# A change to a kernel

A Trainium2 kernel in raw Bass. Each change is traced through the code before it is run; then its result is given, and at the end why.

## The inputs

From the reference program:

~~~python
kernel_name = 'mk_vit_tower_d1_tok_img256_r4_a5154c'
~~~

The reference program's inputs, by name, type and shape:

~~~text
x: float32 [16, 1, 224, 224]
L0_tok_pe_w: float32 [64, 1, 4, 4]
L0_tok_pe_b: float32 [64]
L0_tok_pe_ng: float32 [64]
L0_tok_pe_nb: float32 [64]
L0_tok_n1g: float32 [2, 64]
L0_tok_n1b: float32 [2, 64]
L0_tok_qkv_w: float32 [2, 192, 64]
L0_tok_qkv_b: float32 [2, 192]
L0_tok_rpb: float32 [2, 169, 8]
L0_tok_proj_w: float32 [2, 64, 64]
L0_tok_proj_b: float32 [2, 64]
L0_tok_n2g: float32 [2, 64]
L0_tok_n2b: float32 [2, 64]
L0_tok_w1: float32 [2, 256, 64]
L0_tok_b1: float32 [2, 256]
L0_tok_w2: float32 [2, 64, 256]
L0_tok_b2: float32 [2, 64]
L0_attn_W_fused: float32 [195, 64]
L0_attn_W0: float32 [64, 256]
L0_attn_W1: float32 [256, 64]
L0_attn_P0: float32 [64, 256]
L0_attn_P1: float32 [256, 64]
L0_ffn_gate_w: float32 [64, 8]
L0_ffn_gate_b: float32 [8]
L0_ffn_w1: float32 [8, 64, 256]
L0_ffn_b1: float32 [8, 256]
L0_ffn_w2: float32 [8, 256, 64]
L0_ffn_b2: float32 [8, 64]
~~~

## The kernel

This version passes the check below. Parts that the changes do not touch are left out, as marked.

~~~python
from contextlib import ExitStack
import concourse.bass as bass
from concourse import mybir
F32 = mybir.dt.float32
I32 = mybir.dt.int32
ALU = mybir.AluOpType
ACT = mybir.ActivationFunctionType
AX = mybir.AxisListType
B = 16
C = 64
WS = 7
NW = 8
# ... lines 13 to 20 left out
P = 128
# ... lines 22 to 24 left out
HV = HD + 1
F = 4 * C
# ... lines 27 to 29 left out
CH = 16
CHUNKS = T // CH
QKV3 = 3 * C + 3
FS = P // B
FI = F // FS
# ... lines 35 to 37 left out
TILES = 4
SIZE = TILES * P
SETS = TOKENS // SIZE
# ... lines 41 to 46 left out
class Steps:
    def __init__(self, sem, per):
        self.sem, self.per, self.base, self.n = sem, per, 0, 0
    def start(self, group, done=0):
        self.base, self.n = group * self.per, done
    def did(self, instruction):
        instruction.then_inc(self.sem, 1)
        self.n += 1
    def wait(self, engine):
        engine.wait_ge(self.sem, self.base + self.n)
    def end(self):
        assert self.n == self.per, (self.n, self.per)
class Group:
    def __init__(self, half, odd):
        self.half, self.odd, self.g = half, odd, half * 2 + odd
    def on(self, by):
        return Group(self.half + (self.odd + by) // 2, (self.odd + by) % 2)
# ... lines 64 to 67 left out
def after(engine, sem, value):
    if not isinstance(value, int) or value > 0:
        engine.wait_ge(sem, value)
def settle(engine):
    engine.nop(nofuse=True)
def ones_row(ap):
    return ap[C:C + 1]
def tokens(ap, half):
    return ap.rearrange("(p w) t c -> w t p c", w=2)[half]
def swin_block(nc, k, V, src, dst):
    with ExitStack() as ctx:
        def sb(name, shape, dt=F32):
            return ctx.enter_context(nc.sbuf_tensor(f"{name}_{k}", shape, dt))
        def sem(name):
            return ctx.enter_context(nc.semaphore(f"{name}_{k}"))
# ... lines 83 to 122 left out
        for name in ("pe", "ln1", "ln2"):
            norms[name] = dict(
# ... lines 125 to 128 left out
                chain=Steps(sem(f"{name}_chain"), 9 if name == "pe" else 7), rstd_ready=sem(f"{name}_rstd"))
# ... lines 130 to 148 left out
        def fill_bias():
            first = k_rows[HALF:HALF + N, 0, 0, :, :]
            for u in range(2):
                for w in range(NW):
                    for low, rows in enumerate((k_rows, low_k_rows)[:k + 1]):
                        kind = 2 * low + (w == NW - 1)
                        out = rows[HALF:HALF + N, u, w, :, :]
                        if k and kind:
                            m = masks[HALF:HALF + N, kind - 1, :].unsqueeze(1).broadcast_to([N, NH, N])
                            nc.vector.tensor_tensor(out, first, m, ALU.add)
                        elif (u, w) != (0, 0):
                            nc.vector.tensor_copy(out, first)
        with nc.Block() as block:
            n_loads = 12 if k else 15
            @block.sync
            def _(sp):
# ... lines 165 to 172 left out
                load(b_down[:, :], V["b2"][k:k + 1, :].broadcast_to([P, C]))
# ... lines 174 to 180 left out
                if k == 0:
                    load(w_pe[0:PIX, :], V["pe_t"][:, :])
                    load(w_pe[PIX:PIX + 1, :], V["pe_b"].rearrange("(a c) -> a c", a=1))
                    load(pe_gain[:, :], V["pe_ng"].rearrange("(a c) -> a c", a=1).broadcast_to([P, C]))
                    sp.dma_start(pe_shift[:, :], V["pe_nb"].rearrange("(a c) -> a c", a=1).broadcast_to([P, C])).then_inc(loaded, 16)
                sp.wait_ge(prep_act, 1)
                for w in range(1):
                    for rq in range(WS):
                        for h in range(NH):
                            base = V["rpb_t"][k, h, :]
                            row0 = HALF + rq * WS
                            src_ap = bass.AP(tensor=base.tensor, offset=base.offset + 13 * rq,
# ... lines 193 to 218 left out
            def _(dve):
# ... lines 220 to 245 left out
                nc.vector.tensor_tensor(folded[:, 0:3 * C], ps_a[0:1, 0:3 * C], bias_in[:, 0:3 * C], ALU.add).then_inc(prep, 1)
                nc.vector.tensor_tensor(folded[:, 3 * C:], ps_c[0:1, 0:F], bias_in[:, 3 * C:], ALU.add).then_inc(prep, 1)
# ... lines 248 to 259 left out
        def norm_stats(eng, name, group, x):
# ... lines 261 to 263 left out
            c.did(nc.vector.tensor_reduce(T["s"][:, :], x, AX.X, ALU.add))
# ... lines 265 to 267 left out
            c.did(nc.vector.tensor_tensor(T["xc"][:, :, :], x, T["m"][:, :].unsqueeze(2).broadcast_to([P, PAIRS, C]), ALU.subtract))
# ... lines 269 to 271 left out
            c.did(nc.vector.tensor_reduce(T["ss"][:, :], T["sq"][:, :, :], AX.X, ALU.add))
            c.wait(eng)
            c.did(nc.vector.tensor_scalar(T["var"][:, :], T["ss"][:, :], 1.0 / C, EPS, ALU.mult, ALU.add))
        def norm_apply(eng, name, group, affine=False):
# ... lines 276 to 280 left out
            c.did(nc.vector.tensor_tensor(out, T["xc"][:, :, :], T["rstd"][:, :].unsqueeze(2).broadcast_to([P, PAIRS, C]), ALU.mult))
            if affine:
                c.wait(eng)
                c.did(nc.vector.tensor_tensor(out, out, pe_gain[:, :].unsqueeze(1).broadcast_to([P, PAIRS, C]), ALU.mult))
# ... lines 285 to 287 left out
                c.did(nc.vector.tensor_tensor(xa[:, group.odd, :, :], out, pe_shift[:, :].unsqueeze(1).broadcast_to([P, PAIRS, C]), ALU.add))
            c.end()
        def rsqrt(eng, name, g):
            T = norms[name]
            eng.wait_ge(T["chain"].sem, g * T["chain"].per + 6)
            nc.gpsimd.tensor_tensor(T["rstd"][:, :], T["var"][:, :], neghalf[:, :], ALU.pow).then_inc(T["rstd_ready"], 1)
        PE_N, LN_N = norms["pe"]["chain"].per, 7
        def x_present(eng, group):
            if k == 0:
                eng.wait_ge(norms["pe"]["chain"].sem, group.g * PE_N + PE_N)
            else:
                eng.wait_ge(x_in[group.odd], group.half * 32 + 32)
        def rows_of(group):
            return low_k_rows if k and group.low else k_rows
        def sync_load(sp, group):
            g, u = group.g, group.odd
            if k == 0:
                after(sp, xp_psum, g - 1)
                sp.dma_start(patches[0:PIX, u, :, 0:N],
                             src[:, bass.ds(g, 1), :, :].rearrange("x g w t -> x (g w) t")).then_inc(x_in[u], 16)
            else:
                after(sp, norms["ln1"]["chain"].sem, (g - 2) * LN_N + LN_N)
                settle(sp)
                after(sp, xr_ready, g - 1)
                for half in range(2):
                    sp.dma_start(xa[HALF * half:HALF * half + N, u, :, :],
                                 tokens(src[bass.ds(g, 1)].rearrange("g w t c -> (g w) t c"), half)).then_inc(x_in[u], 16)
        def sync_store(sp, group):
            g, u = group.g, group.odd
            sp.wait_ge(out_ready, g + 1)
            for half in range(2):
                sp.dma_start(tokens(dst[bass.ds(g, 1)].rearrange("g w t c -> (g w) t c"), half),
                             xo[HALF * half:HALF * half + N, u, :, :]).then_inc(stored[u], 16)
        def pe_patch(pe, group):
            g, u = group.g, group.odd
            pe.wait_ge(x_in[u], group.half * 16 + 16)
            after(pe, v_ready, g - 1)
            if isinstance(g, int) and g == 1:
# ... lines 326 to 330 left out
        def pe_transpose(pe, out, x):
            settle(pe)
# ... lines 333 to 335 left out
        def pe_xt(pe, group):
# ... lines 337 to 339 left out
            if k == 0 and not (isinstance(g, int) and g + 1 >= GROUPS):
# ... lines 341 to 351 left out
        def pe_scores(pe, group, p):
# ... lines 353 to 358 left out
            for half in range(2):
                w = 2 * p + half
                i = nc.tensor.matmul(ps_s[p % 2][HALF * half:HALF * half + HALF, 0:KEYS],
# ... lines 362 to 373 left out
        def pe_pv(pe, group, p):
# ... lines 375 to 379 left out
            for half in range(2):
                for hp in range(NH // 2):
                    at = (p * 4 + hp) * 2 * HV
                    i = nc.tensor.matmul(ps_o[HALF * half:HALF * half + HALF, at:at + 2 * HV],
                                         probs_t[:, p % 2, hp, HALF * half:HALF * half + HALF],
                                         v_blk[:, u, 2 * p + half, hp, :], start=True, stop=True)
# ... lines 386 to 401 left out
        def pe_up(pe, group):
            pe.wait_ge(xt2_ready, group.g + 1)
            after(pe, out_ready, group.g)
            for f, bank in enumerate((ps_c, ps_d)):
# ... lines 406 to 444 left out
        def act_gelu(act, group):
            g = group.g
            after(act, y_psum, g)
            for f, bank in enumerate((ps_c, ps_d)):
# ... lines 449 to 459 left out
        def dve_shift(dve, group, p):
# ... lines 461 to 463 left out
            nc.vector.tensor_reduce(row_max[:, p % 2, :], s, AX.X, ALU.max).then_inc(max_ready, 1)
            after(dve, p_psum, g * 4 + (p - 1))
            dve.wait_ge(max_ready, g * 4 + (p + 1))
            nc.vector.tensor_tensor(probs[:, p % 2, :, 0:N], s, row_max[:, p % 2, :].unsqueeze(2).broadcast_to([P, NH, N]),
                                    ALU.subtract).then_inc(shifted, 1)
        def dve_v(dve, group):
# ... lines 470 to 474 left out
            for half in range(2):
                rows = v[HALF * half:HALF * half + HALF]
                nc.vector.tensor_copy(blk[0:HALF, half, :, :, 0:HD], rows[:, :, 0:NH:2, :])
                i = nc.vector.tensor_copy(blk[HALF:P, half, :, :, HV:HV + HD], rows[:, :, 1:NH:2, :])
            i.then_inc(v_ready, 1)
        def dve_oa(dve, group):
# ... lines 481 to 483 left out
            nc.vector.reciprocal(rec[:, :].unsqueeze(2), o[:, :, HD:HV]).then_inc(rec_ready, 1)
            dve.wait_ge(rec_ready, g + 1)
            after(dve, ot_psum, g)
            nc.vector.tensor_tensor(oa[:, :, :].rearrange("p a (h d) -> p (a h) d", d=HD), o[:, :, 0:HD],
                                    rec[:, :].unsqueeze(2).broadcast_to([P, PAIRS * NH, HD]), ALU.mult).then_inc(oa_ready, 1)
        def dve_x1(dve, group):
# ... lines 490 to 493 left out
            nc.vector.tensor_tensor(x1[:, u, :, :], xr[:, u, :, :], ps_d[:, 0:PAIRS * C].rearrange("p (a c) -> p a c", a=PAIRS),
                                    ALU.add).then_inc(x1_ready, 1)
# ... lines 496 to 500 left out
        def dve_out(dve, group):
            g, u = group.g, group.odd
            dve.wait_ge(y_psum, g + 1)
            after(dve, stored[u], group.half * 32)
            dve.wait_ge(x1b_ready, g + 1)
            nc.vector.tensor_tensor(xo[:, u, :, :], x1b[:, u, :, :], ps_c[:, 0:PAIRS * C].rearrange("p (a c) -> p a c", a=PAIRS),
                                    ALU.add).then_inc(out_ready, 1)
        def pool_residual(pool, group):
            x_present(pool, group)
            after(pool, x1_ready, group.g - 1)
            settle(pool)
            nc.gpsimd.tensor_copy(xr[:, group.odd, :, :], xa[:, group.odd, :, :]).then_inc(xr_ready, 1)
        def pool_x1b(pool, group):
# ... lines 514 to 516 left out
            settle(pool)
            nc.gpsimd.tensor_tensor(x1b[:, u, :, :], x1[:, u, :, :],
                                    b_down[:, :].unsqueeze(1).broadcast_to([P, PAIRS, C]), ALU.add).then_inc(x1b_ready, 1)
        def pool_keys(pool, group, part):
            g, u = group.g, group.odd
            if part == 0:
                pool.wait_ge(qk_ready, g * 2 + 2)
                after(pool, s_psum, g * 4 - 4)
                settle(pool)
            windows = slice(part * NW // 2, (part + 1) * NW // 2)
# ... lines 527 to 531 left out
        def steps(eng, step):
            def one(group, low):
                def do(piece, by, *rest):
                    other = group.on(by)
                    if isinstance(other.g, int):
# ... lines 537 to 543 left out
            def run(first, last, low=False):
                with eng.Fori(first // 2, last // 2) as i:
                    one(Group(i, 0), low)
                    one(Group(i, 1), low)
            def peel(first, last):
                for g in range(first, last):
# ... lines 550 to 642 left out
                    do(rstd("ln2"), -1)
                    do(pool_residual, 1)
                    if k == 0:
                        do(rstd("pe"), 3)
                    do(pool_x1b, -1)
                steps(pool, step)
def fast_weights(nc, V, x, scratch):
    with ExitStack() as ctx:
        def sb(name, shape, dt=F32):
            return ctx.enter_context(nc.sbuf_tensor("f_" + name, shape, dt))
        def sem(name):
            return ctx.enter_context(nc.semaphore("f_" + name))
        ps_t, ps_p0, ps_p1, ps_pred, ps_out, ps_flag = [
            ctx.enter_context(nc.psum_tensor(f"f_bank{i}", [P, 512], F32)) for i in range(6)]
        ps_p = [ps_p0, ps_p1]
        w_f = sb("w_f", [C, QKV3])
        ident = sb("ident", [P, P])
        same_image = sb("same_image", [P, P])
        ones = sb("ones", [P, P])
        neghalf = sb("neghalf", [P, 4])
        st = [sb(n, [P, FI, C]) for n in ("s0", "m0", "s1", "m1")]
        s0, m0, s1, m1 = st
        wp = sb("wp", [P, 2, FI, C])
        xs = sb("xs", [P, 2, C])
        xc = sb("xc", [P, 2, C])
        sq = sb("sq", [P, 2, 2 * C])
        small = sb("small", [P, 8, 4])
        xn = sb("xn", [P, 2, C])
        xnt = sb("xnt", [C, 2 * P])
        sg = sb("sg", [P, 2, QKV3])
        pr = sb("pr", [P, 2, QKV3])
        rows = sb("rows", [P, CH, QKV3])
        res = sb("res", [P, CH, C])
# ... lines 676 to 681 stand in the diff
        h, sig, act_, om, ds, da, dhs, h2, sig2, a2 = [sb(n, [P, FI]) for n in
                                                    ("h", "sig", "act", "om", "ds", "da", "dhs", "h2", "sig2", "a2")]
        pred, dp, dps, o_row = [sb(n, [P, C]) for n in ("pred", "dp", "dps", "o_row")]
        nz = sb("nz", [P, 8])
        flag = sb("flag", [P, 1], I32)
        loaded, prep, flag_ready = sem("loaded"), sem("prep"), sem("flag_ready")
        x_in, rows_in, kept, saved = sem("x_in"), sem("rows_in"), sem("kept"), sem("saved")
# ... lines 689 to 697 stand in the diff
        flag_psum, now_ready = sem("flag_psum"), sem("now_ready")
        flag_step = Steps(sem("flag_step"), 6)
        with nc.Block() as block:
            @block.sync
            def _(sp):
                sp.dma_start(w_f[:, :], V["w_fused_t"]).then_inc(loaded, 16)
                for j, (a, b) in enumerate((("W0_t", "P0_t"), ("W1", "P1"))):
                    for t, n in ((st[2 * j], a), (wp[:, j], b)):
                        src = V[n].rearrange("(s f) c -> s (f c)", s=FS).unsqueeze(0).broadcast_to([B, FS, FI * C])
                        sp.dma_start(t[:, :, :].rearrange("p f c -> p (f c)") , src).then_inc(loaded, 16)
            @block.gpsimd
            def _(pool):
                nc.gpsimd.memset(ident[:, :], 0.0).then_inc(prep, 1)
                nc.gpsimd.memset(same_image[:, :], 1.0).then_inc(prep, 1)
                nc.gpsimd.memset(neghalf[:, :], -0.5).then_inc(prep, 1)
                nc.gpsimd.memset(ones[:, :], 1.0).then_inc(prep, 1)
                pool.wait_ge(prep, 4)
                nc.gpsimd.affine_select(out=ident[:, :], in_=ident[:, :], compare_op=ALU.not_equal, fill=1.0,
                                        base=0, pattern=[[-1, P]], channel_multiplier=1).then_inc(prep, 1)
                blocks = same_image[:, :].rearrange("p (b s) -> p b s", s=FS)
                nc.gpsimd.affine_select(out=blocks, in_=blocks, compare_op=ALU.is_ge, fill=0.0, base=0,
                                        pattern=[[-FS, B], [0, FS]], channel_multiplier=1).then_inc(prep, 1)
                pool.wait_ge(prep, 6)
                nc.gpsimd.affine_select(out=blocks, in_=blocks, compare_op=ALU.is_ge, fill=0.0, base=FS - 1,
                                        pattern=[[FS, B], [0, FS]], channel_multiplier=-1).then_inc(prep, 1)
# ... lines 723 to 729 stand in the diff
                nc.vector.tensor_tensor(s1[:, :, :], s1[:, :, :], wp[:, 1], ALU.add)
        def chunks(eng, chunk, skipped=None):
            with eng.Fori(0, CHUNKS) as i:
                eng.wait_ge(flag_ready, i + 1)
                settle(eng)
                live = eng.value_load(flag[0:1, 0:1], min_val=0, max_val=P)
                with eng.If(live > 0):
                    chunk(eng, i)
                with eng.Else():
                    if skipped:
                        skipped(eng)
                    else:
                        eng.nop()
        def in_chunk(eng, i, step):
            def pair(t):
                for u in range(2):
                    step(i * CH + (t + u), t + u, u)
            pair(0)
            settle(eng)
            with eng.Fori(1, CH // 2 - 1) as half:
# ... lines 750 to 761 stand in the diff
                def chunk(sp, i):
                    at = i * CH
                    for j in range(2):
                        sp.dma_start(xs[:, j, :], x[:, bass.ds(at + 8 * j, 8), :]).then_inc(x_in, 16)
                    sp.wait_ge(row_ready, i + 1)
                    for j in range(2):
                        sp.dma_start(scratch[:, 8 * j:8 * j + 8, :], pr[:, j, :]).then_inc(kept, 16)
                    sp.wait_ge(kept, i * 32 + 32)
                    sp.dma_start(rows[:, :, :].rearrange("p t c -> p (t c)"),
# ... lines 771 to 777 stand in the diff
                    settle(sp)
                chunks(sp, chunk)
            @block.tensor
            def _(pe):
                def chunk(pe, i):
                    pe.wait_ge(pre.sem, i * pre.per + 7)
                    settle(pe)
                    for j in range(2):
                        nc.tensor.transpose(ps_t[0:C, j * P:(j + 1) * P], xn[:, j, :], ident[:, :]).then_inc(xt_psum, 1)
                    pe.wait_ge(xt_ready, i + 1)
                    settle(pe)
                    for j in range(2):
# ... lines 790 to 803 stand in the diff
                    nc.tensor.matmul(ps_flag[:, 0:1], ones[:, :], nz[:, 4:5], start=True, stop=True).then_inc(flag_psum, 1)
                chunks(pe, chunk)
            @block.scalar
            def _(act):
                def chunk(act, i):
                    act.wait_ge(xt_psum, i * 2 + 2)
                    nc.scalar.copy(xnt[:, :], ps_t[0:C, 0:2 * P]).then_inc(xt_ready, 1)
                    act.wait_ge(p_psum, i * 2 + 2)
                    for j in range(2):
                        nc.scalar.activation(sg[:, j, 0:3 * C], ps_p[j][:, 0:3 * C], ACT.Sigmoid).then_inc(sg_ready, 1)
                        nc.scalar.activation(pr[:, j, 3 * C:3 * C + 1], ps_p[j][:, 3 * C:3 * C + 1], ACT.Sigmoid, scale=-1.0).then_inc(sg_ready, 1)
                        nc.scalar.activation(pr[:, j, 3 * C + 1:QKV3], ps_p[j][:, 3 * C + 1:QKV3], ACT.Sigmoid).then_inc(sg_ready, 1)
                    act.wait_ge(rows_in, i * 32 + 32)
                    def row(t, u):
                        nc.scalar.copy(now[:, u, :], rows[:, bass.ds(t, 1), :].rearrange("p t c -> p (t c)")).then_inc(now_ready, 1)
                    def step(n, t, u):
# ... lines 820 to 825 stand in the diff
                        if u is not None and not (isinstance(t, int) and t + 1 >= CH):
                            row(t + 1, 1 - u)
                    row(0, 0)
                    in_chunk(act, i, step)
                chunks(act, chunk)
            @block.vector
            def _(dve):
                tt, ts, red = nc.vector.tensor_tensor, nc.vector.tensor_scalar, nc.vector.tensor_reduce
                def norms(c, i):
                    def pair(ap):
                        return ap.unsqueeze(2).broadcast_to([P, 2, C])
                    c.start(i)
                    dve.wait_ge(x_in, i * 32 + 32)
                    c.did(red(small[:, 0, 0:2], xs[:, :, :], AX.X, ALU.add))
                    c.wait(dve)
                    c.did(ts(small[:, 1, 0:2], small[:, 0, 0:2], 1.0 / C, None, ALU.mult))
                    c.wait(dve)
                    c.did(tt(xc[:, :, :], xs[:, :, :], pair(small[:, 1, 0:2]), ALU.subtract))
                    c.wait(dve)
                    c.did(tt(sq[:, :, 0:C], xc[:, :, :], xc[:, :, :], ALU.mult))
                    c.wait(dve)
                    c.did(red(small[:, 2, 0:2], sq[:, :, 0:C], AX.X, ALU.add))
                    c.wait(dve)
                    c.did(ts(small[:, 3, 0:2], small[:, 2, 0:2], 1.0 / C, EPS, ALU.mult, ALU.add))
                    dve.wait_ge(rs_ready, i * 2 + 1)
                    c.did(tt(xn[:, :, :], xc[:, :, :], pair(small[:, 4, 0:2]), ALU.mult))
                    dve.wait_ge(sg_ready, i * 6 + 6)
                    for j in range(2):
                        c.did(tt(pr[:, j, 0:3 * C], ps_p[j][:, 0:3 * C], sg[:, j, 0:3 * C], ALU.mult))
                    c.wait(dve)
                    c.did(tt(sq[:, :, :], pr[:, :, 0:2 * C], pr[:, :, 0:2 * C], ALU.mult))
                    c.wait(dve)
                    c.did(red(small[:, 5, 0:4], sq[:, :, :].rearrange("p j (a c) -> p (j a) c", a=2), AX.X, ALU.add))
                    c.did(ts(pr[:, :, 2 * C:3 * C], pr[:, :, 2 * C:3 * C], 2.0 / C, None, ALU.mult))
                    c.did(ts(pr[:, :, 3 * C + 1:3 * C + 2], pr[:, :, 3 * C + 1:3 * C + 2], -2.0 * LR, None, ALU.mult))
                    dve.wait_ge(rs_ready, i * 2 + 2)
                    c.did(ts(small[:, 7, 0:4], small[:, 6, 0:4], L2_LIMIT, None, ALU.min))
                    c.wait(dve)
                    for j in range(2):
                        v = pr[:, j, 0:2 * C].rearrange("p (a c) -> p a c", a=2)
                        c.did(tt(v, v, small[:, 7, 2 * j:2 * j + 2].unsqueeze(2).broadcast_to([P, 2, C]), ALU.mult))
                    c.end()
                    c.wait(dve)
                    nc.vector.tensor_copy(nz[:, 6:7], pr[:, 0, 0:1]).then_inc(row_ready, 1)
                stt = nc.vector.scalar_tensor_tensor
                def step(n, t, u):
                    c, a = learn, answer
                    if u is not None:
                        kk, v = (now[:, u, j * C:(j + 1) * C] for j in (1, 2))
                        keep, theta, eta = (now[:, u, 3 * C + j:3 * C + j + 1] for j in range(3))
                        c.start(n)
                        dve.wait_ge(now_ready, n + 1)
# ... lines 878 to 886 stand in the diff
                                     act_[:, part].unsqueeze(2).broadcast_to([P, 8, C]), ALU.mult))
                    if has_last(t):
# ... lines 889 to 897 stand in the diff
                        c.did(ts(dps[:, :], dp[:, :], theta, None, ALU.mult))
                        c.did(tt(prod_a[:, :, :], s1[:, :, :], wide(dp[:, :], 1), ALU.mult))
                    if has_last(t):
                        dve.wait_ge(gate2_ready, n)
                        a.did(tt(a2[:, :], h2[:, :], sig2[:, :], ALU.mult))
                    if u is not None:
                        c.wait(dve)
                        c.did(red(da[:, :], prod_a[:, :, :], AX.X, ALU.add))
                        c.wait(dve)
# ... lines 907 to 931 stand in the diff
                    settle(dve)
                    in_chunk(dve, i, step)
# ... lines 934 to 939 stand in the diff
                    c.did(red(nz[:, 4:5], nz[:, 0:4], AX.X, ALU.max))
                    dve.wait_ge(flag_psum, i + 1)
                    dve.wait_ge(saved, i * 16 + 16)
                    c.did(nc.vector.tensor_copy(nz[:, 5:6], ps_flag[:, 0:1]))
                    c.end()
                    c.wait(dve)
                    nc.vector.tensor_copy(flag[:, :], nz[:, 5:6]).then_inc(flag_ready, 1)
                chunks(dve, chunk, lambda dve: dve.sem_inc(flag_ready, 1))
            @block.gpsimd
            def _(pool):
                def chunk(pool, i):
                    pool.wait_ge(pre.sem, i * pre.per + 6)
                    nc.gpsimd.tensor_tensor(small[:, 4, 0:2], small[:, 3, 0:2], neghalf[:, 0:2], ALU.pow).then_inc(rs_ready, 1)
                    pool.wait_ge(pre.sem, i * pre.per + 11)
                    nc.gpsimd.tensor_tensor(small[:, 6, 0:4], small[:, 5, 0:4], neghalf[:, 0:4], ALU.pow).then_inc(rs_ready, 1)
                    def step(n, t, u):
                        at = n * learn.per
                        if u is not None:
                            pool.wait_ge(learn.sem, at + ACT_AT)
                            settle(pool)
                            nc.gpsimd.tensor_scalar(om[:, :], sig[:, :], -1.0, 1.0, ALU.mult, ALU.add).then_inc(pool_ds, 1)
                            pool.wait_ge(pool_ds, n * 2 + 1)
                            nc.gpsimd.tensor_tensor(ds[:, :], om[:, :], act_[:, :], ALU.mult).then_inc(pool_ds, 1)
                            pool.wait_ge(pool_ds, n * 2 + 2)
# ... lines 964 to 973 stand in the diff
                    in_chunk(pool, i, step)
                chunks(pool, chunk)
def experts(nc, V, x, out):
    with ExitStack() as ctx:
        def sb(name, shape, dt=F32):
            return ctx.enter_context(nc.sbuf_tensor("e_" + name, shape, dt))
        def sem(name):
            return ctx.enter_context(nc.semaphore("e_" + name))
        banks = [ctx.enter_context(nc.psum_tensor(f"e_bank{i}", [P, 512], F32)) for i in range(8)]
        ps_t, ps_small, ps_choice, ps_h0, ps_h1, ps_h2, ps_y0, ps_y1 = banks
        ps_h, ps_y = [ps_h0, ps_h1, ps_h2], [ps_y0, ps_y1]
        ps_logit, ps_cum, ps_tot = (ps_small[:, j * TILES * E:(j + 1) * TILES * E].rearrange("p (t e) -> p t e", e=E)
                                    for j in range(3))
        w1 = sb("w1", [P, E, F])
        w2 = sb("w2", [P, E, 2, C])
        b2 = sb("b2", [P, C])
        w_gate = sb("w_gate", [C, E])
        b_gate = sb("b_gate", [1, E])
        ones1 = sb("ones1", [1, P])
        ident = sb("ident", [P, P])
        upto = sb("upto", [P, P])
        ones = sb("ones", [P, P])
        rank = sb("rank", [P, TILES, E])
        neghalf = sb("neghalf", [P, TILES])
        xg = sb("xg", [P, 2, TILES, C])
        xr = sb("xr", [P, 2, TILES, C])
        xc, sq, xn = sb("xc", [P, TILES, C]), sb("sq", [P, TILES, C]), sb("xn", [P, TILES, C])
        s, m, ss, var, rstd = [sb(n, [P, TILES]) for n in ("s", "m", "ss", "var", "rstd")]
        xt = sb("xt", [P, 2, SIZE])
        top, low, first, total, share, pos, kept = [sb(n, [P, TILES]) for n in
                                                    ("top", "low", "first", "total", "share", "pos", "kept")]
        z, ez, eq, choice, place = [sb(n, [P, TILES, E]) for n in ("z", "ez", "eq", "choice", "place")]
        before = sb("before", [P, TILES + 1, E])
# ... lines 1007 to 1010 left out
        res = sb("res", [P, 2, TILES, C])
        loaded, prep, zeroed = sem("loaded"), sem("prep"), sem("zeroed")
        x_in, stored = [sem("x_in0"), sem("x_in1")], [sem("stored0"), sem("stored1")]
        ln = Steps(sem("ln"), 7)
        pick = Steps(sem("pick"), 17)
        end = Steps(sem("end"), 7)
# ... lines 1017 to 1023 left out
        with nc.Block() as block:
            @block.sync
            def _(sp):
# ... lines 1027 to 1033 left out
                load(w1[K1 - 1:K1, :, :], V["moe_b1"].unsqueeze(0))
# ... lines 1035 to 1063 left out
        def tiles(ap, g):
            return ap[bass.ds(g, 1)].rearrange("g t p c -> p (g t) c")
        x_t = x.rearrange("b t c -> (b t) c").rearrange("(g t p) c -> g t p c", t=TILES, p=P)
        out_t = out.rearrange("b t c -> (b t) c").rearrange("(g t p) c -> g t p c", t=TILES, p=P)
        def on_tiles(ap, n):
            return ap.unsqueeze(2).broadcast_to([P, TILES, n])
        def sync_load(sp, group):
            u = group.odd
            after(sp, ln.sem, (group.g - 2) * ln.per + ln.per)
            settle(sp)
            after(sp, xr_ready, group.g - 1)
            settle(sp)
            sp.dma_start(xg[:, u, :, :], tiles(x_t, group.g)).then_inc(x_in[u], 16)
        def sync_store(sp, group):
            u = group.odd
            sp.wait_ge(end.sem, group.g * end.per + end.per)
            settle(sp)
            sp.dma_start(tiles(out_t, group.g), res[:, u, :, :]).then_inc(stored[u], 16)
        def pe_xt(pe, group):
            pe.wait_ge(ln.sem, group.g * ln.per + ln.per)
            settle(pe)
# ... lines 1085 to 1087 left out
        def pe_logits(pe, group):
            pe.wait_ge(xt_ready, group.g + 1)
            after(pe, pick.sem, (group.g - 1) * pick.per + pick.per)
            settle(pe)
# ... lines 1092 to 1095 left out
        def pe_choice(pe, group):
            g = group.g
            pe.wait_ge(pick.sem, g * pick.per + 6)
            after(pe, choice_ready, g)
            settle(pe)
# ... lines 1101 to 1106 left out
        def pe_hidden(pe, group, n):
            g, u = group.g, group.odd
            e, half = n // 2, n % 2
# ... lines 1110 to 1113 left out
            nc.tensor.matmul(ps_h[n % 3][:, :], w1[:, e, half * P:(half + 1) * P], xt[:, u, :], start=True, stop=True).then_inc(h_psum, 1)
        def relu_of(eng, group, n):
            g = group.g
            if n < 0:
                if isinstance(g, int) and g == 0:
# ... lines 1119 to 1121 left out
        def pe_out(pe, group, n):
            g, u = group.g, group.odd
            e, half = n // 2, n % 2
            if n == 0:
                after(pe, end.sem, (g - 2) * end.per + end.per)
# ... lines 1127 to 1130 left out
            for t in range(TILES):
                i = nc.tensor.matmul(ps_y[u][:, t * C:(t + 1) * C], hid[:, n % 3, t * P:(t + 1) * P], w2[:, e, half, :],
# ... lines 1133 to 1146 left out
        def act_exp(act, group):
            act.wait_ge(pick.sem, group.g * pick.per + 2)
# ... lines 1149 to 1152 left out
        tt, ts, red = nc.vector.tensor_tensor, nc.vector.tensor_scalar, nc.vector.tensor_reduce
        def dve_norm(dve, group):
            u, g, c = group.odd, group.g, ln
            c.start(g)
            dve.wait_ge(x_in[u], group.half * 16 + 16)
            c.did(red(s[:, :], xg[:, u, :, :], AX.X, ALU.add))
# ... lines 1159 to 1161 left out
            c.did(tt(xc[:, :, :], xg[:, u, :, :], on_tiles(m[:, :], C), ALU.subtract))
            c.wait(dve)
            c.did(tt(sq[:, :, :], xc[:, :, :], xc[:, :, :], ALU.mult))
            c.wait(dve)
            c.did(red(ss[:, :], sq[:, :, :], AX.X, ALU.add))
            c.wait(dve)
            c.did(ts(var[:, :], ss[:, :], 1.0 / C, EPS, ALU.mult, ALU.add))
            dve.wait_ge(rstd_ready, g + 1)
            after(dve, xt_psum, g)
            c.did(tt(xn[:, :, :], xc[:, :, :], on_tiles(rstd[:, :], C), ALU.mult))
            c.end()
        def dve_choose(dve, group):
# ... lines 1174 to 1176 left out
            c.did(red(top[:, :], ps_logit, AX.X, ALU.max))
            c.wait(dve)
            c.did(tt(z[:, :, :], ps_logit, on_tiles(top[:, :], E), ALU.subtract))
# ... lines 1180 to 1182 left out
            c.did(tt(eq[:, :, :], eq[:, :, :], rank[:, :, :], ALU.mult))
            c.wait(dve)
            c.did(red(first[:, :], eq[:, :, :], AX.X, ALU.max))
            c.wait(dve)
            after(dve, count_psum, g)
            c.did(tt(choice[:, :, :], eq[:, :, :], on_tiles(first[:, :], E), ALU.is_equal))
            dve.wait_ge(ez_ready, g + 1)
            c.did(red(total[:, :], ez[:, :, :], AX.X, ALU.add))
            c.wait(dve)
            c.did(nc.vector.reciprocal(share[:, :], total[:, :]))
        def dve_count(dve, group):
# ... lines 1194 to 1197 left out
            for t in range(TILES):
                c.did(tt(before[:, t + 1, :], before[:, t, :], ps_tot[:, t, :], ALU.add))
                c.wait(dve)
            c.did(tt(place[:, :, :], before[:, 0:TILES, :], ps_cum, ALU.add))
            c.wait(dve)
            c.did(tt(place[:, :, :], place[:, :, :], choice[:, :, :], ALU.mult))
            c.wait(dve)
            c.did(red(pos[:, :], place[:, :, :], AX.X, ALU.add))
# ... lines 1206 to 1209 left out
            c.end()
        def dve_end(dve, group):
            g, u, c = group.g, group.odd, end
            c.start(g)
            dve.wait_ge(hid_used, g * UNITS + UNITS)
            dve.wait_ge(pick.sem, g * pick.per + pick.per)
            c.did(tt(y[:, :, :], ps_y[u][:, 0:TILES * C].rearrange("p (t c) -> p t c", t=TILES),
# ... lines 1217 to 1222 left out
            c.did(tt(over[:, :, :], over[:, :, :], under[:, :, :], ALU.add))
            c.wait(dve)
            settle(dve)
            c.did(nc.vector.copy_predicated(over[:, :, :], finite[:, :, :], y[:, :, :]))
            c.wait(dve)
            after(dve, stored[u], group.half * 16)
            dve.wait_ge(xr_ready, g + 1)
            c.did(tt(res[:, u, :, :], over[:, :, :], xr[:, u, :, :], ALU.add))
            c.end()
        def pool_rstd(pool, group):
            u = group.odd
            pool.wait_ge(ln.sem, group.g * ln.per + 6)
            nc.gpsimd.tensor_tensor(rstd[:, :], var[:, :], neghalf[:, :], ALU.pow).then_inc(rstd_ready, 1)
            pool.wait_ge(x_in[u], group.half * 16 + 16)
            after(pool, end.sem, (group.g - 2) * end.per + end.per)
            settle(pool)
            nc.gpsimd.tensor_copy(xr[:, u, :, :], xg[:, u, :, :]).then_inc(xr_ready, 1)
        def steps(eng, step, a_only, c_only):
# ... lines 1241 to 1246 left out
            last = Group(SETS // 2 - 1, 1)
            step(eng, last, False, True)
            c_only(eng, last)
# ... lines 1250 to 1318 left out
def shift_windows(nc, src, dst):
# ... lines 1320 to 1322 left out
    left, right = slice(0, KEEP * C), slice(KEEP * C, WS * C)
    old_left, old_right = slice(SHIFT * C, WS * C), slice(0, SHIFT * C)
    last = NW - 1
    def image(b):
        o, up, lo = (a[bass.ds(b, 1)].rearrange(f"z {s} -> (z {t}) {u}") for a, s, t, u in (
            (old, "h w r x", "h", "w r x"), (upper, "h w r x", "h", "w r x"), (lower, "w r x", "w", "r x")))
        moves = []
        for rows, old_rows, down in ((slice(0, KEEP), slice(SHIFT, WS), 0), (slice(KEEP, WS), slice(0, SHIFT), 1)):
            h, h_last = slice(down, last + down), last if not down else 0
            moves += [(up[:, :, rows, left].rearrange("h w r x -> (h w) r x"),
                       o[h, :, old_rows, old_left].rearrange("h w r x -> (h w) r x")),
                      (up[:, last, rows, right], o[h, 0, old_rows, old_right]),
                      (lo[:, rows, left], o[h_last, :, old_rows, old_left]),
                      (lo[0:last, rows, right], o[h_last, 1:NW, old_rows, old_right]),
                      (lo[last, rows, right], o[h_last, 0, old_rows, old_right])]
            moves += [(up[:, 0:last, rows.start + r, right], o[h, 1:NW, old_rows.start + r, old_right])
# ... lines 1339 to 1341 left out
def unshift_windows(nc, src, dst):
# ... lines 1343 to 1345 left out
    left, right = slice(0, KEEP * C), slice(KEEP * C, WS * C)
    last = NW - 1
    inner = slice(SHIFT, SIDE - KEEP)
    edge = slice((SIDE - KEEP) * C, SIDE * C)
    wrapped = slice(0, SHIFT * C)
    def image(b):
        im, up, lo = (a[bass.ds(b, 1)].rearrange(f"z {s} -> (z {t}) {u}") for a, s, t, u in (
            (img, "i x", "i", "x"), (upper, "h w r x", "h", "w r x"), (lower, "w r x", "w", "r x")))
        mid = im[inner].rearrange("(h r) x -> h r x", r=WS)
        moves = [(mid[:, :, edge], up[:, last, :, left]), (mid[:, :, wrapped], up[:, last, :, right])]
        moves += [(mid[:, r, SHIFT * C:(SIDE - KEEP) * C].rearrange("h (w x) -> h w x", w=last), up[:, 0:last, r, :])
                  for r in range(WS)]
        for rows, at in ((slice(0, KEEP), slice(SIDE - KEEP, SIDE)), (slice(KEEP, WS), slice(0, SHIFT))):
            moves += [(im[at, SHIFT * C:(SIDE - KEEP) * C].rearrange("r (w x) -> r w x", w=last),
                       lo[0:last, rows, :].rearrange("w r x -> r w x")),
                      (im[at, edge], lo[last, rows, left]), (im[at, wrapped], lo[last, rows, right])]
        return moves
    move_images(nc, "unshift", image)
def move_images(nc, name, image):
    with nc.semaphore(name + "_0") as s0, nc.semaphore(name + "_1") as s1, nc.Block() as block:
        def half(eng, sem, first):
# ... lines 1367 to 1372 left out
        def _(sp):
            half(sp, s0, 0)
        @block.scalar
        def _(act):
            half(act, s1, B // 2)
def vit_tower(nc, V, out):
# ... lines 1379 to 1387 left out
    fast_weights(nc, V, x, dram("rows_kept", [B, CH, QKV3]))
    experts(nc, V, x, out)
def kernel(**inputs):
# ... lines 1391 to 1399 left out
    cuts = (slice(0, -WS), slice(-WS, -SHIFT), slice(-SHIFT, None))
    for i, rows in enumerate(cuts):
        for j, cols in enumerate(cuts):
# ... lines 1403 to 1425 left out
~~~

## The check

Each version is built for the chip and then run in the instruction-level simulator with its race detector on. The run must end, and the outputs must be finite and agree with the reference within bounds. A version can fail by a data race, a semaphore race, a deadlock, NaN or inf, wrong values, a read of memory that it has not written, or a refusal by the build. The simulator fills memory that was never written with NaN and refuses most reads of bytes that still belong to an earlier tile.

## Change 1, to the kernel above

~~~diff
--- before.py
+++ after.py
@@ -676,6 +676,7 @@
         now = sb("now", [P, 2, QKV3])
         prod_a = sb("prod_a", [P, FI, C])
         prod_b = sb("prod_b", [P, FI, C])
+        em1 = sb("em1", [P, FI, C])
         prod_e = sb("prod_e", [P, FI, C])
         prod_f = sb("prod_f", [P, FI, C])
         prod_g = sb("prod_g", [P, FI, C])
@@ -689,9 +690,11 @@
         pre = Steps(sem("pre"), 16)
         xt_psum, xt_ready, p_psum = sem("xt_psum"), sem("xt_ready"), sem("p_psum")
         sg_ready, rs_ready, row_ready = sem("sg_ready"), sem("rs_ready"), sem("row_ready")
-        learn = Steps(sem("learn"), 18)
-        answer = Steps(sem("answer"), 4)
-        H_AT, ACT_AT, B_AT, DPS_AT, S0_AT, H2_AT, A2_AT = 2, 3, 4, 10, 16, 1, 2
+        learn = Steps(sem("learn"), 17)
+        answer = Steps(sem("answer"), 2)
+        added = Steps(sem("added"), 2)
+        H_AT, ACT_AT, B_AT, DPS_AT, DHS_AT, S0_AT, H2_AT, A2_AT = 2, 3, 4, 10, 13, 17, 1, 2
+        s1_ready, em1_ready, m1_ready, outer_ready = sem("s1_ready"), sem("em1_ready"), sem("m1_ready"), sem("outer_ready")
         gate_ready, ds_ready, e_ready, pred_psum = sem("gate_ready"), sem("ds_ready"), sem("e_ready"), sem("pred_psum")
         f_ready, g_ready, gate2_ready, out_psum = sem("f_ready"), sem("g_ready"), sem("gate2_ready"), sem("out_psum")
         pool_ds = sem("pool_ds")
@@ -723,7 +726,7 @@
             @block.vector
             def _(dve):
                 nc.vector.memset(m0[:, :, :], 0.0)
-                nc.vector.memset(m1[:, :, :], 0.0)
+                nc.vector.memset(m1[:, :, :], 0.0).then_inc(m1_ready, 1)
                 nc.vector.memset(flag[:, :], 1).then_inc(flag_ready, 1)
                 dve.wait_ge(loaded, 16 * 5)
                 nc.vector.tensor_tensor(s0[:, :, :], s0[:, :, :], wp[:, 0], ALU.add)
@@ -750,12 +753,12 @@
                 pair(half * 2)
             pair(CH - 2)
             step(i * CH + CH, CH, None)
-        def has_last(t):
-            return not isinstance(t, int) or t > 0
+        def has_last(t, by=1):
+            return not isinstance(t, int) or t >= by
         def wide(ap, axis):
             return ap.unsqueeze(axis).broadcast_to([P, FI, C])
-        def eights(ap):
-            return [ap[:, 8 * j:8 * j + 8, :].rearrange("p f c -> p (f c)") for j in range(FI // 8)]
+        def fours(ap):
+            return [ap[:, 4 * j:4 * j + 4, :].rearrange("p f c -> p (f c)") for j in range(FI // 4)]
         with nc.Block() as block:
             @block.sync
             def _(sp):
@@ -771,7 +774,7 @@
                                  scratch.rearrange("b t c -> b (t c)").unsqueeze(1).broadcast_to([B, FS, CH * QKV3])).then_inc(rows_in, 16)
                     sp.dma_start(res[:, :, :].rearrange("p t c -> p (t c)"),
                                  x[:, bass.ds(at, CH), :].rearrange("b t c -> b (t c)").unsqueeze(1).broadcast_to([B, FS, CH * C])).then_inc(rows_in, 16)
-                    sp.wait_ge(answer.sem, (i * CH + CH) * answer.per)
+                    sp.wait_ge(added.sem, (i * CH + CH) * added.per)
                     sp.dma_start(x[:, bass.ds(at, CH), :].rearrange("b t c -> b (t c)"),
                                  res[0:P:FS, :, :].rearrange("p t c -> p (t c)")).then_inc(saved, 16)
                     sp.wait_ge(saved, i * 16 + 16)
@@ -790,14 +793,15 @@
                         nc.tensor.matmul(ps_p[j][:, 0:QKV3], xnt[:, j * P:(j + 1) * P], w_f[:, :], start=True, stop=True).then_inc(p_psum, 1)
                     def step(n, t, u):
                         if u is not None:
-                            for j, e in enumerate(eights(prod_b)):
-                                pe.wait_ge(learn.sem, n * learn.per + (B_AT + j))
-                                last = nc.tensor.matmul(ps_pred[:, :], same_image[:, :], e, start=(j == 0), stop=(j == 3))
+                            for j, e in enumerate(fours(prod_b)):
+                                if j % 2 == 0:
+                                    pe.wait_ge(learn.sem, n * learn.per + (B_AT + j // 2))
+                                last = nc.tensor.matmul(ps_pred[:, 0:4 * C], same_image[:, :], e, start=(j == 0), stop=(j == 7))
                             last.then_inc(pred_psum, 1)
                         if has_last(t):
                             pe.wait_ge(g_ready, n)
-                            for j, e in enumerate(eights(prod_g)):
-                                last = nc.tensor.matmul(ps_out[:, :], same_image[:, :], e, start=(j == 0), stop=(j == 3))
+                            for j, e in enumerate(fours(prod_g)):
+                                last = nc.tensor.matmul(ps_out[:, 0:4 * C], same_image[:, :], e, start=(j == 0), stop=(j == 7))
                             last.then_inc(out_psum, 1)
                     in_chunk(pe, i, step)
                     pe.wait_ge(flag_step.sem, i * 6 + 5)
@@ -820,6 +824,8 @@
                         if u is not None:
                             act.wait_ge(learn.sem, n * learn.per + H_AT)
                             nc.scalar.activation(sig[:, :], h[:, :], ACT.Sigmoid).then_inc(gate_ready, 1)
+                            act.wait_ge(m1_ready, n + 1)
+                            nc.scalar.activation(em1[:, :, :], m1[:, :, :], ACT.Copy, scale=now[:, u, 3 * C + 2:3 * C + 3]).then_inc(em1_ready, 1)
                         if has_last(t):
                             act.wait_ge(answer.sem, (n - 1) * answer.per + H2_AT)
                             nc.scalar.activation(sig2[:, :], h2[:, :], ACT.Sigmoid).then_inc(gate2_ready, 1)
@@ -878,9 +884,18 @@
                         c.did(tt(prod_a[:, :, :], s0[:, :, :], wide(kk, 1), ALU.mult))
                         c.wait(dve)
                         c.did(red(h[:, :], prod_a[:, :, :], AX.X, ALU.add))
+                    if has_last(t):
+                        dve.wait_ge(m1_ready, n + 1)
+                        if has_last(t, 2):
+                            dve.wait_ge(g_ready, n - 1)
+                        last = now[:, 1 - (u or 0), 3 * C:3 * C + 1]
+                        stt(out=s1[:, :, :], in0=s1[:, :, :], scalar=last, in1=m1[:, :, :], op0=ALU.mult, op1=ALU.add).then_inc(s1_ready, 1)
+                    if u is not None:
                         dve.wait_ge(gate_ready, n + 1)
                         c.did(tt(act_[:, :], h[:, :], sig[:, :], ALU.mult))
                         c.wait(dve)
+                        if has_last(t):
+                            dve.wait_ge(s1_ready, n)
                         for j in range(4):
                             part = slice(8 * j, 8 * j + 8)
                             c.did(tt(prod_b[:, part, :], s1[:, part, :],
@@ -889,9 +904,11 @@
                         a.start(n - 1)
                         dve.wait_ge(f_ready, n)
                         a.did(red(h2[:, :], prod_f[:, :, :], AX.X, ALU.add))
+                    if has_last(t, 2):
+                        add_answer(n - 2, t - 2)
                     if u is not None:
                         dve.wait_ge(pred_psum, n + 1)
-                        c.did(red(pred[:, :], ps_pred[:, :].rearrange("p (f c) -> p c f", c=C), AX.X, ALU.add))
+                        c.did(red(pred[:, :], ps_pred[:, 0:4 * C].rearrange("p (f c) -> p c f", c=C), AX.X, ALU.add))
                         c.wait(dve)
                         c.did(stt(out=dp[:, :], in0=pred[:, :], scalar=2.0 / C, in1=v, op0=ALU.mult, op1=ALU.subtract))
                         c.wait(dve)
@@ -907,25 +924,28 @@
                         dve.wait_ge(ds_ready, n + 1)
                         c.did(stt(out=dhs[:, :], in0=da[:, :], scalar=theta, in1=ds[:, :], op0=ALU.mult, op1=ALU.mult))
                         c.wait(dve)
-                        c.did(tt(prod_a[:, :, :], wide(dhs[:, :], 2), wide(kk, 1), ALU.mult))
+                        lo, hi = slice(0, FI // 2), slice(FI // 2, FI)
+                        c.did(tt(prod_a[:, lo, :], dhs[:, lo].unsqueeze(2).broadcast_to([P, FI // 2, C]),
+                                 kk.unsqueeze(1).broadcast_to([P, FI // 2, C]), ALU.mult))
                         c.wait(dve)
-                        c.did(stt(out=m0[:, :, :], in0=m0[:, :, :], scalar=eta, in1=prod_a[:, :, :], op0=ALU.mult, op1=ALU.add))
+                        for half in (lo, hi):
+                            if half is hi:
+                                dve.wait_ge(outer_ready, n + 1)
+                            c.did(stt(out=m0[:, half, :], in0=m0[:, half, :], scalar=eta, in1=prod_a[:, half, :], op0=ALU.mult, op1=ALU.add))
                         c.wait(dve)
                         c.did(stt(out=s0[:, :, :], in0=s0[:, :, :], scalar=keep, in1=m0[:, :, :], op0=ALU.mult, op1=ALU.add))
-                        dve.wait_ge(e_ready, n + 1)
-                        c.did(stt(out=m1[:, :, :], in0=m1[:, :, :], scalar=eta, in1=prod_e[:, :, :], op0=ALU.mult, op1=ALU.add))
-                        c.wait(dve)
-                        if has_last(t):
-                            dve.wait_ge(g_ready, n)
-                        c.did(stt(out=s1[:, :, :], in0=s1[:, :, :], scalar=keep, in1=m1[:, :, :], op0=ALU.mult, op1=ALU.add))
                         c.end()
-                    if has_last(t):
-                        dve.wait_ge(out_psum, n)
-                        a.did(red(o_row[:, :], ps_out[:, :].rearrange("p (f c) -> p c f", c=C), AX.X, ALU.add))
-                        a.wait(dve)
-                        r = res[:, bass.ds(t - 1, 1), :].rearrange("p t c -> p (t c)")
-                        a.did(tt(r, r, o_row[:, :], ALU.add))
-                        a.end()
+                    else:
+                        add_answer(n - 1, t - 1)
+                def add_answer(n, t):
+                    a = added
+                    a.start(n)
+                    dve.wait_ge(out_psum, n + 1)
+                    a.did(red(o_row[:, :], ps_out[:, 0:4 * C].rearrange("p (f c) -> p c f", c=C), AX.X, ALU.add))
+                    a.wait(dve)
+                    r = res[:, bass.ds(t, 1), :].rearrange("p t c -> p (t c)")
+                    a.did(tt(r, r, o_row[:, :], ALU.add))
+                    a.end()
                 def chunk(dve, i):
                     norms(pre, i)
                     dve.wait_ge(rows_in, i * 32 + 32)
@@ -934,6 +954,7 @@
                     c = flag_step
                     c.start(i)
                     dve.wait_ge(learn.sem, (i * CH + CH) * learn.per)
+                    dve.wait_ge(s1_ready, i * CH + CH)
                     for j, s in enumerate(st):
                         c.did(nc.vector.tensor_scalar(prod_a[:, :, :], s[:, :, :], 0.0, None, ALU.not_equal, ALU.max, accum_out=nz[:, j:j + 1]))
                         c.wait(dve)
@@ -964,10 +985,20 @@
                             nc.gpsimd.tensor_tensor(ds[:, :], ds[:, :], sig[:, :], ALU.add).then_inc(ds_ready, 1)
                             pool.wait_ge(learn.sem, at + DPS_AT)
                             nc.gpsimd.tensor_tensor(prod_e[:, :, :], wide(act_[:, :], 2), wide(dps[:, :], 1), ALU.mult).then_inc(e_ready, 1)
+                            pool.wait_ge(learn.sem, at + DHS_AT)
+                            kk = now[:, u, C:2 * C]
+                            nc.gpsimd.tensor_tensor(prod_a[:, FI // 2:, :], dhs[:, FI // 2:].unsqueeze(2).broadcast_to([P, FI // 2, C]),
+                                                    kk.unsqueeze(1).broadcast_to([P, FI // 2, C]), ALU.mult).then_inc(outer_ready, 1)
                         if has_last(t):
+                            pool.wait_ge(s1_ready, n)
+                            settle(pool)
                             pool.wait_ge(answer.sem, (n - 1) * answer.per + A2_AT)
                             nc.gpsimd.tensor_tensor(prod_g[:, :, :], s1[:, :, :], wide(a2[:, :], 2), ALU.mult).then_inc(g_ready, 1)
                         if u is not None:
+                            pool.wait_ge(e_ready, n + 1)
+                            settle(pool)
+                            pool.wait_ge(em1_ready, n + 1)
+                            nc.gpsimd.tensor_tensor(m1[:, :, :], em1[:, :, :], prod_e[:, :, :], ALU.add).then_inc(m1_ready, 1)
                             pool.wait_ge(learn.sem, at + S0_AT)
                             q = now[:, u, 0:C]
                             nc.gpsimd.tensor_tensor(prod_f[:, :, :], s0[:, :, :], wide(q, 1), ALU.mult).then_inc(f_ready, 1)
~~~

### Trace

1. The hunks in order.
 - `em1`: new SBUF buffer, [128, 32, 64] fp32.
 - Steps: `learn` goes from 18 to 17 and `answer` from 4 to 2; `added` (2) and `DHS_AT`=13 appear, `S0_AT` goes from 16 to 17, with four new semaphores.
 - Setup: `memset(m1)` increments `m1_ready`.
 - Helpers: `has_last(t, by)`; `eights` becomes `fours`.
 - SP: waits on `added` instead of `answer`.
 - PE: eight 256-column matmuls into `ps_pred` and `ps_out`.
 - ACT: `em1 = m1 * eta`.
 - DVE: the s1 update moves into the next step. `add_answer` trails by up to two steps. The outer product and m0 update are halved. The m1 update leaves DVE.
 - Flag: an additional `s1_ready` wait.
 - Pool: upper half of `prod_a`, an `s1_ready` wait before `prod_g`, and the m1 add.

2. Do the counts match? DVE `learn` dids: prod_a 1, h 2, act_ 3, prod_b 4 to 7, pred 8, dp 9, dps 10, s1*dp 11, da 12, dhs 13, low outer 14, m0 halves 15 and 16, s0 17. `H_AT`, `ACT_AT`, `B_AT`, `DPS_AT`, `DHS_AT` and `S0_AT` all agree, and `c.end()` sees 17. `answer` holds h2 (1) and a2 (2). `add_answer` does two dids and its own `end()`.

3. Are all 16 answers added once? Steps 0 and 1 add nothing, because `has_last(1, 2)` is false. Steps 2 to 15 add tokens 0 to 13. Step 16 adds 14 through `n - 2` and 15 through the `else`, which pairs with the last `if u is not None`. `added` rises by 32 per chunk, which is what SP's `(i * CH + CH) * added.per` asks.

4. PE pieces: FI is 256/8 = 32, so `fours` gives eight [128, 256] views. Pieces 2j and 2j+1 lie in prod_b rows 8j to 8j+7, covered by `B_AT + j // 2`. `start` at j 0 and `stop` at j 7 form one group over columns 0:256, and the reduction reads exactly those. Each bank holds one open group, as the Trainium skill's PSUM page asks.

5. `m1_ready`: the memset makes it 1, and token n makes it n+2. ACT at token n waits n+1, so it reads m1 of token n-1 (or the zeros). DVE in step t, with n = 16i+t, waits n+1, so s1 takes m1 of the previous token. Pool overwrites m1 in step t after `em1_ready, n + 1` and, for t ≥ 1, after `s1_ready, n`; both readers have finished. At t = 0 the earlier readers are the last s1 update and the flag scans, ordered by `flag_ready`, which every engine waits on at chunk entry.

6. `em1`: ACT's next write waits for `m1_ready`, which the Pool add increments after reading em1. First read follows `em1_ready`. The scale `now[:, u, 3C+2]` is eta; it was copied by ACT itself, so is a same-engine read covered? ACT first waits `learn` at `H_AT`, and DVE reached that only after `now_ready, n + 1`. A [P,1] pointer scale on an ACTIVATE is a form the Trainium skill describes on its ScalarE page, and `Copy` is a cheap function present in every table set.

7. `now` slots: the delayed s1 update reads keep from slot `1 - (u or 0)`. For u=0 that is 1, for u=1 it is 0, and for step 16 it is 1, where token 15 lives. Can ACT overwrite it with `row(t + 1, 1 - u)` first? In step t ACT issues that row after waiting for h2 of token n-1. DVE issues h2 after prod_b, which waited `s1_ready, n`. The keep read is therefore complete. In step 16 no row is issued. Pool's reads of kk and q in that slot are covered by `outer_ready` and `f_ready`, both waited on before h2.

8. s1: who still reads the old s1 when DVE updates it in step t? prod_g of token t-2 came in Pool step t-1 and made `g_ready` n-1; DVE waits exactly that for t ≥ 2. At t=1 no prod_g has run in this chunk, and the former chunk's was consumed by `out_psum`. DVE's own readers, prod_b and s1*dp, were waited through `learn`. After the update, prod_b waits `s1_ready, n`, and Pool's prod_g does the same. The flag scan waits 16i+16, the number of updates made by step 16.

9. `ps_out` and `prod_g` with the later add: PE writes token t-1's result in step t, and DVE reads it only in step t+1. Does PE's step t+1 overwrite it? That write needs `g_ready` n+1, hence a2 of step t+1, issued by DVE after `add_answer`, whose reduction was waited by `a.wait(dve)`. The same a2 lies behind `out_psum`, so Pool cannot overwrite prod_g while PE still reads it. In step 16, token 14 is added before a2, and token 15 after. `o_row`'s second write waits for `out_psum`, which lies behind that a2, itself later in DVE's queue than token 14's add; the Trainium skill calls that queue strict FIFO.

10. Halved outer product: da was reduced and waited before dhs, so Pool's write into `prod_a` rows 16 to 31 after `DHS_AT` destroys nothing live. DVE writes rows 0 to 15 meanwhile, which are disjoint. m0's high half waits `outer_ready, n + 1`. The following `c.wait` covers both halves before s0. The next full write of prod_a by DVE comes after these waits, and dhs is rewritten only after Pool's read.

11. Removed DVE wait on `e_ready`: it protected dps, act_ and prod_e. Pool now waits for `e_ready, n + 1` itself before the add. DVE's next act_ and dps writes follow `m1_ready` of that add; Pool's next prod_e follows them. This also supplies a completion wait between the two Pool instructions, as the GPSIMD page requires for dependencies across cores.

12. Cycle check, middle step t=6. DVE needs m1, g and f from Pool step 5 and gate_ready from ACT. It then finishes h2, answer 4, pred and a2, and reaches dhs. Pool does ds, prod_e, the high outer product, then prod_g (s1 and a2 done), then m1, then prod_f after S0. DVE's `outer_ready` is met by an item ahead of prod_g. ACT's em1 needs Pool step 5 and, by the `H_AT` wait ahead of it, DVE's h of step 6. PE waits for g of step 6 after supplying pred of step 6, and DVE in step 6 asks only for `out_psum` n-1. No edge returns. In step 16, Pool does only prod_g, PE then gives out_psum, and the final add proceeds.

13. Space is a growth of 8 KiB per partition on roughly 115 KiB of visible buffers. Added engine operands are all SBUF for Pool; ps_out is read by DVE only. `em1` and the other names are written before use. Arithmetic is unchanged: eta*m1 + prod_e, then keep*s1 + m1.

14. No fault remains. The riskiest access is the late read of `now[:, 1 - u]` by the s1 update against ACT's next row; it is closed by `dve.wait_ge(s1_ready, n)` ahead of h2, on which ACT waits. The residual doubt is the builder's handling of the added symbolic waits. The forecast is a pass.

Verdict before the run: it passes the check (chance of passing: 85 in 100).

### Result

The version failed with a data race.

~~~text
RaceCondition: Single-core race (core 0)
READ(f_s0) without proper synchronization with prior op WRITE(f_s0) which is DVE instruction #8959, but this READ is only synchronized with DVE instructions through #8958.
Prior Instruction I-10337 : DVE TensorScalarPtr wait:S[f_learn]>=R[DVE_tmp_10334] out=[dt.float32@f_s0_set:[[2048, 128], [1, 2048]]] in=[dt.float32@f_s0_set:[[2048, 128], [1, 2048]], dt.float32@f_now_set+192:[[390, 128], [1, 1]], dt.float32@f_m0_set:[[2048, 128], [1, 2048]]] op0=AluOpType.mult reverse0=False op1=AluOpType.add reverse1=False apply_transpose=False is_tensor_scalar_addr=False is_scalar_tensor_tensor=True is_tensor_tensor_scan=False negate_second_output=False  update:S[f_learn]++1
Current Instruction I-10339 : DVE TensorTensor wait:S[f_now_ready]>=R[DVE_tmp_10233] out=[dt.float32@f_prod_a_set:[[2048, 128], [1, 2048]]] in=[dt.float32@f_s0_set:[[2048, 128], [1, 2048]], dt.float32@f_now_set+259:[[390, 128], [0, 32], [1, 64]]] op=AluOpType.mult  update:S[f_learn]++1
~~~

## Trying a fix

DVE instruction #8959 (I-10337) is the s0 update, `c.did(stt(out=s0...`, which writes `f_s0`. I-10339 is the next token's `c.did(tt(prod_a[:, :, :], s0[:, :, :], wide(kk, 1), ALU.mult))`; its waits reach only #8958. Queue order alone does not make that read safe. Before the change, the m1 update followed s0, and its `c.wait(dve)` covered s0 before the step ended. Moving that update to Pool removed this wait: s0 is now did 17, followed only by `c.end()`. In the next step, `now_ready, n + 1` counts an ACT copy that does not depend on it. A repair must make DVE wait for `learn` at `n * learn.per` before the read. `c.wait(dve)` after `c.start(n)` asks for exactly this; the delayed s1 update already has `s1_ready`.

~~~diff
--- before.py
+++ after.py
@@ -882,4 +882,5 @@
                         c.start(n)
                         dve.wait_ge(now_ready, n + 1)
+                        c.wait(dve)
                         c.did(tt(prod_a[:, :, :], s0[:, :, :], wide(kk, 1), ALU.mult))
                         c.wait(dve)
~~~

After `c.start(n)` the count is zero, so the wait asks for 17n: every did of the former token, the s0 update last. Those increments are issued earlier in DVE's queue and depend on nothing later, so no deadlock arises; at token 0 it asks for zero. No count or buffer changes. Later reads of s1, m1 and `prod_a` have their own waits. The remaining risk is a race that this first stop hid. Chance of passing: 85 in 100.

The patched version passed the check.

The run confirms that waiting for the former token's 17 `learn` increments before `prod_a` reads s0 removes the race; the patched version was not run on a chip. The patch cures the fault. The try's "must" was too strong: by the printed code, a DVE wait for `f_ready` at n before that read would order it too, since Pool raises that count only after waiting for the s0 update; this was not run. At the first step of a chunk the wait asks for nothing new: setup or the flag step's `learn` wait has already ordered s0. No overlap that correctness allows and no part of the change is given up.

## Why change 1 failed

The rule is the message's: queue order on DVE does not cover a read of what an earlier DVE instruction wrote. The Trainium skill's VectorE page agrees: the DRAIN does not make a same-engine read-after-write safe. Its stale reads were measured on a just-written tail and a [P,1] scalar; here 2048 elements are read from the front, so harm on a chip is not run and unclear.

The trace in hindsight. No step visited s0 across the token boundary. Step 8 asked who reads and writes s1. Step 11 treated the removed block but accounted only for "Removed DVE wait on `e_ready`", leaving out the `c.wait(dve)` deleted beside it. Step 10 followed s0 only as far as its own input: "The following `c.wait` covers both halves before s0". Step 2 had already listed s0 as the last did before `c.end()`; following the queue one step further leads to `c.start(n)` and the read.

Step 14's "No fault remains" falls with the missed read.

To carry over. When a block is moved to another engine or step, list every wait deleted with it and check that each write such a wait covered is still ordered, by a wait, a chain of waits or an explicit drain, before its next read, in the next trip of the loop too and even on the same engine.
